# A change to a kernel

A Trainium2 kernel in Tile for eight cores. Each change is traced through the code before it is run; then its result is given, and at the end why.

## The reference

~~~python
import numpy as np
import jax
import jax.numpy as jnp
def _softmax(x, axis=-1):
    return jax.nn.softmax(x, axis=axis)
def _gelu(x):
    return jax.nn.gelu(x, approximate=True)
def _silu(x):
    return jax.nn.silu(x)
def _sigmoid(x):
    return jax.nn.sigmoid(x)
def _layernorm(x, axis=-1, eps=1e-05):
    m = jnp.mean(x, axis=axis, keepdims=True)
    v = jnp.var(x, axis=axis, keepdims=True)
    return (x - m) / jnp.sqrt(v + eps)
def _scatter_add(tgt, idx, src, axis=0):
    return tgt.at[idx].add(src)
def _segment_sum(src, seg, n):
    return jax.ops.segment_sum(src, seg, n)
kernel_name = 'mk_rec_standalone_d1_rec_r8_a2f685'
def setup_float32(seed: int=0):
    np.random.seed(seed)
    _w = jnp.asarray
    def _rec_inputs():
        import jax
        import jax.numpy as jnp
        _rk = jax.random.key(0)
        r_entity_idxs = jax.random.bernoulli(jax.random.fold_in(_rk, 1), 0.5, (1024, 12500)).astype(jnp.float32)
        return r_entity_idxs
    r_entity_idxs = _rec_inputs()
    def _L0_rec_setup():
        import jax, jax.numpy as jnp
        import numpy as np
        BATCH = 256
        N_ENTITIES = 12500
        LATENT = 128
        key = jax.random.key(0)
        k1, k2 = jax.random.split(key)
        entity_idxs = jax.random.randint(k1, (BATCH, N_ENTITIES), 0, 2).astype(jnp.float32)
        W = jax.random.normal(k2, (LATENT, N_ENTITIES), dtype=jnp.float32) * (1.0 / np.sqrt(N_ENTITIES))
        return {'entity_idxs': entity_idxs, 'W': W}
    _L0_rec_all = _L0_rec_setup()
    _L0_rec_in = {k: v for k, v in _L0_rec_all.items() if k in ('W',)}
    del _L0_rec_all
    return {'r_entity_idxs': r_entity_idxs, 'L0_rec_W': _L0_rec_in['W']}
def reference_float32(r_entity_idxs, L0_rec_W):
    import jax
    import jax.numpy as jnp
    def _L0_rec_ref(entity_idxs, W):
        import jax, jax.numpy as jnp
        import numpy as np
        BATCH = 256
        N_ENTITIES = 12500
        LATENT = 128
        entities = jnp.einsum('be,le->bl', entity_idxs, W)
        s = jnp.sum(entity_idxs, axis=1)
        s_safe = jnp.where(s != 0, s, 1.0)
        scale = jnp.where(s != 0, 1.0 / s_safe, 1.0)
        return entities * scale[:, None]
    y = _L0_rec_ref(r_entity_idxs, L0_rec_W)
    return y
_drawn_inputs = setup_float32
def setup_float32(seed=0):
    import zlib
    import numpy as np
    out = dict(_drawn_inputs(seed))
    spreads = {}
    factors = {}
    for name, (base, spread) in spreads.items():
        noise = np.random.default_rng([zlib.crc32(name.encode()), seed]).standard_normal(out[name].shape)
        drawn = base * np.exp(spread * noise) if base else spread * noise
        out[name] = jnp.asarray(drawn.astype(out[name].dtype))
    for name, factor in factors.items():
        out[name] = (out[name] * factor).astype(out[name].dtype)
    return out
def setup_inputs():
    return {k: jnp.asarray(v).astype(jnp.bfloat16) for k, v in setup_float32(0).items()}
def reference(**inputs):
    out = reference_float32(**{k: v.astype(jnp.float32) for k, v in inputs.items()})
    return jax.tree.map(lambda v: v.astype(jnp.bfloat16), out)
~~~

## The kernel

This version passes the check below.

~~~python
import concourse.bass as bass
from concourse import mybir
from concourse.libnrt import ArmIdentity
from concourse.masks import make_identity
from concourse.replica_groups import get_dma_mask_from_physical
BF = mybir.dt.bfloat16
F32 = mybir.dt.float32
U32 = mybir.dt.uint32
ALU = mybir.AluOpType
P = 128
E = 12500
CE = 1536
G = CE // 4
NB = 8
CB = G // 64
REM0 = 8 * CE
REM = E - REM0
LOADS = [(0, 4), (4, 8), (12, 4), (16, 4), (20, 4), (24, 4), (28, 4)]
POOL = {3: (2, 3), 4: (3,)}
NQ = 4
R1 = 5
R2 = NB - R1
HL = 64
TURN = (1, 0, 2, 3)
LEFT = {0: 7, 6: 5, 7: 6, **{k + 1: k for k in range(R1)}}
GROUPS = [list(range(8))]
PE_, ACT_, POOL_, SP_, DVE_ = (
    mybir.EngineType.PE,
    mybir.EngineType.Activation,
    mybir.EngineType.Pool,
    mybir.EngineType.SP,
    mybir.EngineType.DVE,
)
def input_shard_spec():
    return {}
def kernel(tc, ins, outs):
    nc = tc.nc
    x, w, out = ins["r_entity_idxs"], ins["L0_rec_W"], outs[0]
    phys_of = {a.logical: a.pa for a in (ArmIdentity(k, n=128) for k in range(128))}
    def mask(src, dst):
        return get_dma_mask_from_physical(phys_of[src].phys, phys_of[dst].phys)
    def units(dst, ranks):
        return sum(mask(dst - dst % 8 + q, dst).bit_count() for q in ranks)
    with (
        tc.tile_pool(name="sb", bufs=1) as sb,
        tc.tile_pool(name="ps", bufs=1, space=bass.MemoryType.PSUM) as ps,
        tc.manual_schedule(engines={PE_, ACT_, DVE_, POOL_, SP_}),
    ):
        ident = sb.tile([P, P], BF, name="ident")
        wst = sb.tile([P, 4, G], BF, name="wst")
        wtr = sb.tile([P, CB, P], U32, name="wtr")
        wt1 = sb.tile([P, CB, 2, 129], BF, name="wt1")
        xst = [
            sb.tile([P, n, G], BF, name=f"xst{h0}") for h0, n in LOADS
        ]
        def staged(k):
            for t, (h0, n) in zip(xst, LOADS):
                if h0 <= 4 * k < h0 + n:
                    return t[:].rearrange("p (h u) e -> p u h e", h=4)[:, k - h0 // 4]
        xtr = [sb.tile([P, CB, P], U32, name=f"xtr{k}") for k in range(NB)]
        xl = sb.tile([P, 256], BF, name="xl")
        wl = sb.tile([P, 256], BF, name="wl")
        xlt = sb.tile([P, 2, P], BF, name="xlt")
        wlt = sb.tile([P, 2, 129], BF, name="wlt")
        part = [sb.tile([P, 130], BF, name=f"part{k}") for k in range(R1)]
        recv1 = sb.tile([P, 9, 130], BF, name="recv1")
        recv2 = sb.tile([P, R2 - 1, 9, 130], BF, name="recv2")
        r7 = sb.tile([P, 2, 9, HL], BF, name="r7")
        got7 = sb.tile([P, 130], BF, name="got7")
        s7 = sb.tile([P, 9], F32, name="s7")
        ygat = sb.tile([P, NQ, P], BF, name="ygat")
        y1 = sb.tile([P, P], BF, name="y1")
        y2 = sb.tile([P, NB - NQ, P], BF, name="y2")
        gate = sb.tile([P, 2], BF, name="gate")
        small = sb.tile([P, 4, 2, 4], F32, name="small")
        part += [recv2[:, k, 7, :] for k in range(R2 - 1)]
        nc.vector.memset(wt1[:, :, :, 128:129], 1.0)
        nc.vector.memset(wlt[:, :, 128:129], 1.0)
        def rows(k, cols):
            if k < NQ:
                v = x[: NQ * P, cols].rearrange("(i h t) e -> t i h e", h=4, t=NQ)
                return v[TURN[k]]
            first = k - k % 2
            v = x[first * P : (first + 2) * P, cols]
            return v.rearrange("(h i t) e -> t i h e", h=4, t=2)[k % 2]
        def load_piece(eng, r, k, j, h):
            eng.dma_start(
                out=xst[j][:, 4 * k + h - LOADS[j][0], :],
                in_=rows(k, slice(r * CE, (r + 1) * CE))[:, h, :].rearrange(
                    "i (g e) -> g i e", g=4
                ),
            )
        def load(eng, r, dst, src, groups=range(4)):
            for g in groups:
                c = r * CE + g * G
                eng.dma_start(
                    out=dst[32 * g : 32 * g + 32, :, :],
                    in_=src(slice(c, c + G)),
                )
        def load_block(eng, r, j, groups=range(4)):
            load(eng, r, xst[j][:], lambda c: rows(LOADS[j][0] // 4, c), groups)
        def load_left(eng, k):
            v = rows(k, slice(E - 256, E))
            eng.dma_start(out=xl[:], in_=v.rearrange("i h e -> h i e"))
        def pair(cols):
            return x[: NQ * P, cols].rearrange("(i s u) e -> u i s e", s=8, u=2)[0]
        for arm in tc.SwitchCoreId([SP_, POOL_], n=128):
            r = arm.logical % 8
            for h in range(LOADS[0][1]):
                load_piece(nc.gpsimd, r, 0, 0, h)
            load_left(nc.gpsimd, LEFT[r])
            nc.gpsimd.dma_start(out=wl[:], in_=w[:, E - 256 : E])
            load(nc.sync, r, wst[:], lambda c: w[:, c].rearrange("(h i) e -> i h e", i=32))
            for j in range(1, len(LOADS) - 2):
                h0, n = LOADS[j]
                if n == 8:
                    load(nc.sync, r, xst[j][:], pair)
                else:
                    load_block(nc.sync, r, j, [g for g in range(4) if g not in POOL.get(j, ())])
            for h in range(4):
                load_piece(nc.sync, r, NB - 2, len(LOADS) - 2, h)
            for h in (1, 3):
                load_piece(nc.sync, r, NB - 1, len(LOADS) - 1, h)
        make_identity(nc, ident[:])
        def turn(dst, src, c0, c1):
            nc.vector.transpose(
                out=dst[:, c0:c1, :].rearrange("p c (h i) -> p h c i", i=32),
                in_=src[:, :, 64 * c0 : 64 * c1].bitcast(U32),
            )
        for c in range(0, CB, 2):
            turn(wtr[:], wst[:], c, c + 2)
            nc.scalar.copy(
                out=wt1[:, c : c + 2, :, 0:128].rearrange("p c t l -> p c l t"),
                in_=wtr[:, c : c + 2, :].bitcast(BF).rearrange("p c (l t) -> p c l t", t=2),
            )
        def keep_busy(acc, n):
            for _ in range(n):
                nc.tensor.matmul(
                    acc[:],
                    lhsT=wtr[:, CB - 1, 0:64].bitcast(BF),
                    rhs=wtr[:, CB - 2 : CB, :].bitcast(BF).rearrange("p c e -> p (c e)"),
                    start=True,
                    stop=True,
                )
        def evac(dst, acc):
            nc.scalar.copy(out=dst[:, 0:128], in_=acc[:, 0:128])
            nc.scalar.copy(out=dst.bitcast(F32)[:, 64:65], in_=acc[:, 128:129])
        def turns(k, sizes=(4,), cuts=((0, CB),)):
            t, h = staged(k), 0
            for q, n in enumerate(sizes):
                for c0, c1 in cuts if q == len(sizes) - 1 else [(0, CB)]:
                    turn(xtr[k][:, :, 32 * h : 32 * (h + n)], t[:, h : h + n, :], c0, c1)
                h += n
        def product(k, acc, l0=0, l1=129):
            xb = xtr[k][:].bitcast(BF).rearrange("p c (b t) -> p c t b", t=2)
            for c in range(CB):
                for t in range(2):
                    nc.tensor.matmul(
                        acc[:, 0 : l1 - l0],
                        lhsT=xb[:, c, t, :],
                        rhs=wt1[:, c, t, l0:l1],
                        start=(c == 0 and t == 0),
                        stop=(c == CB - 1 and t == 1),
                    )
        sizes = [128, REM - 128]
        accr = ps.tile([P, 512], F32, name="accr")
        tp = accr[:, 256:512].bitcast(BF).rearrange("p (q j e) -> p q j e", q=2, j=2)
        def left_turn():
            o = 256 - REM
            for q, sz in enumerate(sizes):
                for j, t in enumerate((xl, wl)):
                    nc.tensor.transpose(
                        tp[0:sz, q, j, :], t[:, o + q * P : o + q * P + sz], ident[:]
                    )
        def left_copy():
            for q, sz in enumerate(sizes):
                nc.scalar.copy(out=xlt[0:sz, q, :], in_=tp[0:sz, q, 0, :])
                nc.scalar.copy(out=wlt[0:sz, q, 0:128], in_=tp[0:sz, q, 1, :])
        def left():
            for q, sz in enumerate(sizes):
                nc.tensor.matmul(
                    accr[:, 0:129],
                    lhsT=xlt[0:sz, q, :],
                    rhs=wlt[0:sz, q, :],
                    start=q == 0,
                    stop=q == 1,
                )
            nc.scalar.copy(out=recv1[:, 8, :].bitcast(F32)[:, 64:65], in_=accr[:, 128:129])
            nc.scalar.copy(out=s7[:, 8:9], in_=accr[:, 128:129])
            evac(got7[:], accr)
            for b in range(2):
                nc.scalar.copy(out=r7[:, b, 8, :], in_=accr[:, HL * b : HL * b + HL])
        def fold(acc, srcs, n=P):
            for j, s in enumerate(srcs):
                nc.tensor.matmul(
                    acc[:, 0:n],
                    lhsT=ident[:],
                    rhs=s,
                    start=False,
                    stop=j == len(srcs) - 1,
                    skip_group_check=True,
                )
        def sums(got):
            return got.bitcast(F32)[..., 64]
        def divisor(sm, parts):
            nc.vector.reduce_sum(out=sm[:, :, 0], in_=parts, axis=mybir.AxisListType.X)
            nc.vector.scalar_tensor_tensor(
                out=sm[:, :, 1],
                in0=sm[:, :, 0],
                scalar=0.0,
                in1=sm[:, :, 0],
                op0=ALU.is_equal,
                op1=ALU.add,
            )
            nc.vector.reciprocal(out=sm[:, :, 2], in_=sm[:, :, 1])
        with tc.collective(
            replica_groups=GROUPS, shared_outs=[recv1[:], recv2[:], r7[:], s7[:], ygat[:], y2[:, 0, :]], sems=8
        ) as cc:
            s1, s3, own, s6, s7all, s7near, *s7far = cc.sems
            sent = [0] * 128
            def push(me, to, dst, src, sem):
                pa = phys_of[to]
                m = mask(me, to)
                sent[me] += m.bit_count()
                cc.remote_dma(
                    dst,
                    src,
                    remote_sem=sem,
                    local_sem=own,
                    dma_engine_mask=m,
                    pid=pa.pnc,
                    routing_id=pa.rid,
                )
            acc = [
                ps.tile([P, 512], F32, name=f"acc{k}", tag="acc", bufs=2)
                if k < R1
                else ps.tile([P, 512], F32, name=f"acc{k}")
                for k in range(NB)
            ]
            acc7 = [ps.tile([P, 512], F32, name="acc7b"), acc[NB - 1]]
            def row_block(k):
                if k:
                    turns(k)
                else:
                    turns(k, (1, 1, 1, 1), ((0, CB // 2), (CB // 2, CB)))
                product(k, acc[k])
                evac(part[k][:] if k < R1 else part[k], acc[k])
            def to_reducer(me, k):
                if me % 8 == k + 1:
                    nc.gpsimd.tensor_copy(recv1[:, k + 1, :], part[k][:])
                else:
                    push(me, me - me % 8 + k + 1, recv1[:, me % 8, :], part[k][:], s1)
            def peers(r):
                return [q for q in range(8) if q != r]
            keep_busy(acc[NB - 1], 4)
            row_block(0)
            row_block(1)
            for arm in tc.SwitchCoreId([POOL_], n=128):
                for j, groups in POOL.items():
                    load_block(nc.gpsimd, arm.logical % 8, j, groups)
                nc.gpsimd.tensor_copy(gate[:], part[1][:, 0:2])
                for h in (0, 2):
                    load_piece(nc.gpsimd, arm.logical % 8, NB - 1, len(LOADS) - 1, h)
            row_block(2)
            left_turn()
            row_block(3)
            left_copy()
            row_block(4)
            left()
            row_block(5)
            turns(6, (2, 2))
            product(6, acc[6])
            evac(part[6], acc[6])
            turns(7, (2, 2), ((0, 2), (2, 4), (4, CB)))
            product(7, acc7[1], HL, 129)
            product(7, acc7[0], 0, HL)
            nc.scalar.copy(out=s7[:, 7:8], in_=acc7[1][:, HL : HL + 1])
            for b in (1, 0):
                nc.scalar.copy(out=r7[:, b, 7, :], in_=acc7[b][:, 0:HL])
            def store(eng, k0, n, src):
                dst = out[k0 * P : (k0 + n) * P, :]
                eng.dma_start(
                    out=dst.rearrange("(i h t) l -> h i (t l)", h=4, t=n)
                    if k0 < NQ
                    else dst.rearrange("(p t) l -> p t l", t=n),
                    in_=src,
                )
            for arm in tc.SwitchCoreId([PE_, ACT_, DVE_, POOL_, SP_], n=128):
                me, r = arm.logical, arm.logical % 8
                base = me - r
                for k in (4, 0, 1, 2, 3, 5, 6):
                    if k < R1:
                        to_reducer(me, k)
                    elif r:
                        sem = s6 if k == 6 else s1
                        if LEFT[r] == k:
                            push(me, base, recv2[:, k - R1, 8, :], got7[:], sem)
                        push(me, base, recv2[:, k - R1, r - 1, :], part[k], sem)
                if r:
                    push(me, base, s7[:, r - 1 : r], s7[:, 7:8], s7all)
                    for b in (1, 0):
                        push(
                            me,
                            base,
                            r7[:, b, r - 1, :],
                            r7[:, b, 7, :],
                            s7far[b] if r > 3 else s7near,
                        )
                if 1 <= r <= R1:
                    cc.wait_inc(s1, units(me, peers(r)), acquire=[recv1[:, 0:8, :]])
                    sm = small[:, 0, 0:1, :]
                    divisor(sm, sums(recv1[:].rearrange("p (n r) e -> p n r e", n=1)))
                    fold(accr, [recv1[:, j, 0:128] for j in range(8)])
                    nc.scalar.mul(y1[:], accr[:, 0:128], sm[:, 0, 2:3])
                    push(
                        me, base, ygat[:, TURN[r - 1], :] if r <= NQ else y2[:, 0, :], y1[:], s3
                    )
                if not r:
                    got = [recv2[:, 0, 0:7, :], recv2[:, 0, 8, :]]
                    cc.wait_inc(s1, units(me, peers(0) + [6]), acquire=got)
                    fold(acc[5], [recv2[:, 0, j, 0:128] for j in (8, *range(7))])
                    sm = small[:, 0, 0:1, :]
                    divisor(sm, sums(recv2[:, 0:1]))
                    nc.scalar.mul(y2[:, 1, :], acc[5][:, 0:128], sm[:, 0, 2:3])
                    got = [recv2[:, 1, 0:7, :], recv2[:, 1, 8, :]]
                    cc.wait_inc(s6, units(me, peers(0) + [7]), acquire=got)
                    fold(acc[6], [recv2[:, 1, j, 0:128] for j in (8, *range(7))])
                    sm = small[:, 1, 0:1, :]
                    divisor(sm, sums(recv2[:, 1:2]))
                    nc.scalar.mul(y2[:, 2, :], acc[6][:, 0:128], sm[:, 0, 2:3])
                    cc.wait_inc(s7all, units(me, peers(0)), acquire=[s7[:, 0:7]])
                    sm = small[:, 2, 0:1, :]
                    divisor(sm, s7[:].rearrange("p (n r) -> p n r", n=1))
                    cc.wait_inc(s7near, 2 * units(me, [1, 2, 3]), acquire=[r7[:, :, 0:3, :]])
                    for b in (1, 0):
                        fold(acc7[b], [r7[:, b, j, :] for j in (8, 0, 1, 2)], HL)
                    for b in (1, 0):
                        cc.wait_inc(s7far[b], units(me, [4, 5, 6, 7]), acquire=[r7[:, b, 3:7, :]])
                        fold(acc7[b], [r7[:, b, j, :] for j in range(3, 7)], HL)
                    nc.scalar.mul(y2[:, 3, HL:P], acc7[1][:, 0:HL], sm[:, 0, 2:3])
                    nc.vector.tensor_scalar_mul(y2[:, 3, 0:HL], acc7[0][:, 0:HL], sm[:, 0, 2:3])
                    cc.wait_inc(s3, units(me, range(1, R1 + 1)), acquire=[ygat[:], y2[:, 0, :]])
                    store(nc.sync, 0, NQ, ygat[:])
                    store(nc.gpsimd, NQ, 2, y2[:, 0:2, :])
                    store(nc.sync, NQ + 2, 2, y2[:, 2:4, :])
                cc.wait_inc(own, sent[me], block_collective=True)
~~~

## The check

Each version is built for the chip and then run in the instruction-level simulator with its race detector on. The run must end, and the outputs must be finite and agree with the reference within bounds. A version can fail by a data race, a semaphore race, a deadlock, NaN or inf, wrong values, a read of memory that it has not written, or a refusal by the build. The simulator fills memory that was never written with NaN and refuses most reads of bytes that still belong to an earlier tile. Tile gives a tile its slot at its first write; tiles of one tag take their slots in the order in which the code first writes them, while other ready work may be reordered; a deadlock over slots is found when the kernel is built.

## Change 1, to the kernel above

~~~diff
--- before.py
+++ after.py
@@ -16,12 +16,11 @@
 REM0 = 8 * CE
 REM = E - REM0
 LOADS = [(0, 4), (4, 8), (12, 4), (16, 4), (20, 4), (24, 4), (28, 4)]
-POOL = {3: (2, 3), 4: (3,)}
-NQ = 4
+POOL = {3: (2, 3), 4: (2, 3)}
+QUADS = ((1, 0, 2, 5), (3, 4, 6, 7))
 R1 = 5
 R2 = NB - R1
 HL = 64
-TURN = (1, 0, 2, 3)
 LEFT = {0: 7, 6: 5, 7: 6, **{k + 1: k for k in range(R1)}}
 GROUPS = [list(range(8))]
 PE_, ACT_, POOL_, SP_, DVE_ = (
@@ -68,21 +67,19 @@
         r7 = sb.tile([P, 2, 9, HL], BF, name="r7")
         got7 = sb.tile([P, 130], BF, name="got7")
         s7 = sb.tile([P, 9], F32, name="s7")
-        ygat = sb.tile([P, NQ, P], BF, name="ygat")
+        y = [sb.tile([P, 4, P], BF, name=f"y{q}") for q in range(2)]
         y1 = sb.tile([P, P], BF, name="y1")
-        y2 = sb.tile([P, NB - NQ, P], BF, name="y2")
         gate = sb.tile([P, 2], BF, name="gate")
         small = sb.tile([P, 4, 2, 4], F32, name="small")
         part += [recv2[:, k, 7, :] for k in range(R2 - 1)]
         nc.vector.memset(wt1[:, :, :, 128:129], 1.0)
         nc.vector.memset(wlt[:, :, 128:129], 1.0)
+        def place(k):
+            return next((q, b.index(k)) for q, b in enumerate(QUADS) if k in b)
         def rows(k, cols):
-            if k < NQ:
-                v = x[: NQ * P, cols].rearrange("(i h t) e -> t i h e", h=4, t=NQ)
-                return v[TURN[k]]
-            first = k - k % 2
-            v = x[first * P : (first + 2) * P, cols]
-            return v.rearrange("(h i t) e -> t i h e", h=4, t=2)[k % 2]
+            q, t = place(k)
+            v = x[4 * q * P : 4 * (q + 1) * P, cols]
+            return v.rearrange("(i h t) e -> t i h e", h=4, t=4)[t]
         def load_piece(eng, r, k, j, h):
             eng.dma_start(
                 out=xst[j][:, 4 * k + h - LOADS[j][0], :],
@@ -100,10 +97,11 @@
         def load_block(eng, r, j, groups=range(4)):
             load(eng, r, xst[j][:], lambda c: rows(LOADS[j][0] // 4, c), groups)
         def load_left(eng, k):
-            v = rows(k, slice(E - 256, E))
-            eng.dma_start(out=xl[:], in_=v.rearrange("i h e -> h i e"))
+            q, t = place(k)
+            v = x[4 * q * P : 4 * (q + 1) * P, E - 256 : E]
+            eng.dma_start(out=xl[:], in_=v.rearrange("(p t) e -> t p e", t=4)[t])
         def pair(cols):
-            return x[: NQ * P, cols].rearrange("(i s u) e -> u i s e", s=8, u=2)[0]
+            return x[: 4 * P, cols].rearrange("(i s u) e -> u i s e", s=8, u=2)[0]
         for arm in tc.SwitchCoreId([SP_, POOL_], n=128):
             r = arm.logical % 8
             for h in range(LOADS[0][1]):
@@ -124,11 +122,11 @@
         make_identity(nc, ident[:])
         def turn(dst, src, c0, c1):
             nc.vector.transpose(
-                out=dst[:, c0:c1, :].rearrange("p c (h i) -> p h c i", i=32),
+                out=dst[:, :, c0:c1, :],
                 in_=src[:, :, 64 * c0 : 64 * c1].bitcast(U32),
             )
         for c in range(0, CB, 2):
-            turn(wtr[:], wst[:], c, c + 2)
+            turn(wtr[:].rearrange("p c (h i) -> p h c i", h=4), wst[:], c, c + 2)
             nc.scalar.copy(
                 out=wt1[:, c : c + 2, :, 0:128].rearrange("p c t l -> p c l t"),
                 in_=wtr[:, c : c + 2, :].bitcast(BF).rearrange("p c (l t) -> p c l t", t=2),
@@ -146,10 +144,10 @@
             nc.scalar.copy(out=dst[:, 0:128], in_=acc[:, 0:128])
             nc.scalar.copy(out=dst.bitcast(F32)[:, 64:65], in_=acc[:, 128:129])
         def turns(k, sizes=(4,), cuts=((0, CB),)):
-            t, h = staged(k), 0
+            t, h, dst = staged(k), 0, xtr[k][:].rearrange("p c (i h) -> p h c i", h=4)
             for q, n in enumerate(sizes):
                 for c0, c1 in cuts if q == len(sizes) - 1 else [(0, CB)]:
-                    turn(xtr[k][:, :, 32 * h : 32 * (h + n)], t[:, h : h + n, :], c0, c1)
+                    turn(dst[:, h : h + n], t[:, h : h + n, :], c0, c1)
                 h += n
         def product(k, acc, l0=0, l1=129):
             xb = xtr[k][:].bitcast(BF).rearrange("p c (b t) -> p c t b", t=2)
@@ -214,9 +212,9 @@
             )
             nc.vector.reciprocal(out=sm[:, :, 2], in_=sm[:, :, 1])
         with tc.collective(
-            replica_groups=GROUPS, shared_outs=[recv1[:], recv2[:], r7[:], s7[:], ygat[:], y2[:, 0, :]], sems=8
+            replica_groups=GROUPS, shared_outs=[recv1[:], recv2[:], r7[:], s7[:], y[0][:], y[1][:]], sems=8
         ) as cc:
-            s1, s3, own, s6, s7all, s7near, *s7far = cc.sems
+            s1, s3a, s3b, own, s6, s7near, *s7far = cc.sems
             sent = [0] * 128
             def push(me, to, dst, src, sem):
                 pa = phys_of[to]
@@ -277,13 +275,13 @@
             nc.scalar.copy(out=s7[:, 7:8], in_=acc7[1][:, HL : HL + 1])
             for b in (1, 0):
                 nc.scalar.copy(out=r7[:, b, 7, :], in_=acc7[b][:, 0:HL])
-            def store(eng, k0, n, src):
-                dst = out[k0 * P : (k0 + n) * P, :]
-                eng.dma_start(
-                    out=dst.rearrange("(i h t) l -> h i (t l)", h=4, t=n)
-                    if k0 < NQ
-                    else dst.rearrange("(p t) l -> p t l", t=n),
-                    in_=src,
+            def y_of(k):
+                q, t = place(k)
+                return y[q][:, t, :]
+            def store(q):
+                nc.sync.dma_start(
+                    out=out[4 * q * P : 4 * (q + 1) * P, :].rearrange("(p t) l -> p t l", t=4),
+                    in_=y[q][:],
                 )
             for arm in tc.SwitchCoreId([PE_, ACT_, DVE_, POOL_, SP_], n=128):
                 me, r = arm.logical, arm.logical % 8
@@ -297,50 +295,49 @@
                             push(me, base, recv2[:, k - R1, 8, :], got7[:], sem)
                         push(me, base, recv2[:, k - R1, r - 1, :], part[k], sem)
                 if r:
-                    push(me, base, s7[:, r - 1 : r], s7[:, 7:8], s7all)
+                    sem7 = s7far if r > 3 else [s7near, s7near]
+                    push(me, base, s7[:, r - 1 : r], s7[:, 7:8], sem7[1])
                     for b in (1, 0):
-                        push(
-                            me,
-                            base,
-                            r7[:, b, r - 1, :],
-                            r7[:, b, 7, :],
-                            s7far[b] if r > 3 else s7near,
-                        )
+                        push(me, base, r7[:, b, r - 1, :], r7[:, b, 7, :], sem7[b])
                 if 1 <= r <= R1:
                     cc.wait_inc(s1, units(me, peers(r)), acquire=[recv1[:, 0:8, :]])
                     sm = small[:, 0, 0:1, :]
                     divisor(sm, sums(recv1[:].rearrange("p (n r) e -> p n r e", n=1)))
                     fold(accr, [recv1[:, j, 0:128] for j in range(8)])
                     nc.scalar.mul(y1[:], accr[:, 0:128], sm[:, 0, 2:3])
-                    push(
-                        me, base, ygat[:, TURN[r - 1], :] if r <= NQ else y2[:, 0, :], y1[:], s3
-                    )
+                    push(me, base, y_of(r - 1), y1[:], s3b if r > 3 else s3a)
                 if not r:
                     got = [recv2[:, 0, 0:7, :], recv2[:, 0, 8, :]]
                     cc.wait_inc(s1, units(me, peers(0) + [6]), acquire=got)
                     fold(acc[5], [recv2[:, 0, j, 0:128] for j in (8, *range(7))])
                     sm = small[:, 0, 0:1, :]
                     divisor(sm, sums(recv2[:, 0:1]))
-                    nc.scalar.mul(y2[:, 1, :], acc[5][:, 0:128], sm[:, 0, 2:3])
+                    nc.scalar.mul(y_of(5), acc[5][:, 0:128], sm[:, 0, 2:3])
+                    cc.wait_inc(
+                        s7near,
+                        3 * units(me, [1, 2, 3]),
+                        acquire=[r7[:, :, 0:3, :], s7[:, 0:3]],
+                    )
+                    for b in (1, 0):
+                        fold(acc7[b], [r7[:, b, j, :] for j in (8, 0, 1, 2)], HL)
                     got = [recv2[:, 1, 0:7, :], recv2[:, 1, 8, :]]
                     cc.wait_inc(s6, units(me, peers(0) + [7]), acquire=got)
                     fold(acc[6], [recv2[:, 1, j, 0:128] for j in (8, *range(7))])
                     sm = small[:, 1, 0:1, :]
                     divisor(sm, sums(recv2[:, 1:2]))
-                    nc.scalar.mul(y2[:, 2, :], acc[6][:, 0:128], sm[:, 0, 2:3])
-                    cc.wait_inc(s7all, units(me, peers(0)), acquire=[s7[:, 0:7]])
+                    nc.scalar.mul(y_of(6), acc[6][:, 0:128], sm[:, 0, 2:3])
                     sm = small[:, 2, 0:1, :]
-                    divisor(sm, s7[:].rearrange("p (n r) -> p n r", n=1))
-                    cc.wait_inc(s7near, 2 * units(me, [1, 2, 3]), acquire=[r7[:, :, 0:3, :]])
                     for b in (1, 0):
-                        fold(acc7[b], [r7[:, b, j, :] for j in (8, 0, 1, 2)], HL)
-                    for b in (1, 0):
-                        cc.wait_inc(s7far[b], units(me, [4, 5, 6, 7]), acquire=[r7[:, b, 3:7, :]])
+                        far = [r7[:, b, 3:7, :]] + ([s7[:, 3:7]] if b else [])
+                        cc.wait_inc(s7far[b], (b + 1) * units(me, [4, 5, 6, 7]), acquire=far)
+                        if b:
+                            divisor(sm, s7[:].rearrange("p (n r) -> p n r", n=1))
                         fold(acc7[b], [r7[:, b, j, :] for j in range(3, 7)], HL)
-                    nc.scalar.mul(y2[:, 3, HL:P], acc7[1][:, 0:HL], sm[:, 0, 2:3])
-                    nc.vector.tensor_scalar_mul(y2[:, 3, 0:HL], acc7[0][:, 0:HL], sm[:, 0, 2:3])
-                    cc.wait_inc(s3, units(me, range(1, R1 + 1)), acquire=[ygat[:], y2[:, 0, :]])
-                    store(nc.sync, 0, NQ, ygat[:])
-                    store(nc.gpsimd, NQ, 2, y2[:, 0:2, :])
-                    store(nc.sync, NQ + 2, 2, y2[:, 2:4, :])
+                    nc.scalar.mul(y_of(7)[:, HL:P], acc7[1][:, 0:HL], sm[:, 0, 2:3])
+                    nc.vector.tensor_scalar_mul(y_of(7)[:, 0:HL], acc7[0][:, 0:HL], sm[:, 0, 2:3])
+                    near = [y_of(k) for k in range(3)]
+                    cc.wait_inc(s3a, units(me, [1, 2, 3]), acquire=near)
+                    store(0)
+                    cc.wait_inc(s3b, units(me, range(4, R1 + 1)), acquire=[y[1][:, 0:2, :]])
+                    store(1)
                 cc.wait_inc(own, sent[me], block_collective=True)
~~~

### Trace

1. The diff in order.
   - Constants: `POOL[4]` becomes `(2, 3)`, and `QUADS` replaces `NQ` and `TURN`.
   - Tiles: `ygat` and `y2` go, and `y = [sb.tile([P, 4, P], BF, name=f"y{q}") for q in range(2)]` comes in. `y1` stays.
   - `place`, `rows`, `load_left`, `pair`: row order of `x`.
   - `turn`/`turns`: the output view is passed in, and `xtr` columns become `(i h)`.
   - Collective: `shared_outs` takes `y[0]` and `y[1]`. Semaphores: `s3` splits into `s3a`/`s3b`, and `s7all` goes.
   - `y_of` is new and `store` is rewritten. Pushes of `s7`, `r7` and `y1` change semaphores.
   - Rank 0's waits and folds are reordered, with two stores instead of three.

2. Row order. `place(1)=(0,0)`, `place(0)=(0,1)`, `place(2)=(0,2)`, `place(5)=(0,3)`, and blocks 3, 4, 6, 7 give `(1,0..3)`. `rows` reads x row 512q+16i+4h+t.
   - Does `pair` still agree for blocks 1 and 2? It reads 16i+2s with s=2h+u, so 16i+4h+2u. Block 1 is u=0 (t=0) and block 2 is u=1 (t=2). It agrees.
   - `turns` now puts (i,h) at column b=4i+h, so the row is 512q+4b+t. `store` writes `"(p t) l -> p t l"`, row 4p+t with p=b.
   - `load_left` puts row 4p+t on partition p, the same b. First, middle and last blocks (0, 3, 7) all line up.

3. Is the new transpose output legal? It has free dims h (step 1), c (step 128), i (step 4, 32 long): three free dims, as many as the former h, c, i. Types remain U32 in SBUF. Sizes `(1,1,1,1)` and `(2,2)` slice h, and the cuts slice c, so every column is still written before `product`. For `wtr` the `(h i)` view is passed in, giving the former elements. The step of 16 bytes costs speed only.

4. Loads. With `POOL[4]=(2, 3)` SP loads groups 0, 1 of `xst20` and Pool loads 2, 3. Together they cover 128 partitions, each once.

5. Semaphore counts at rank 0. Eight sems unpack as six names plus `s7far` of two.
   - `s7near`: ranks 1, 2, 3 each push `s7`, `r7` b=1 and `r7` b=0, three per rank, awaited with `3 * units(me, [1, 2, 3])`.
   - `s7far[1]`: ranks 4 to 7 push `s7` and `r7` b=1, two per rank; the wait is `(b + 1)` = 2 times. `s7far[0]`: one each, and 1 times is awaited.
   - `s3a`: ranks 1, 2, 3. `s3b`: ranks 4, 5, matching `range(4, R1 + 1)`.
   Each wait demands the entire total of its semaphore, so no part of it can stand in for another.

6. Does the divisor of block 7 read sums that have arrived? It runs at b=1, after `s7near` (`s7[:, 0:3]`) and `s7far[1]` (`s7[:, 3:7]`). Columns 7 and 8 are local copies. It precedes both final multiplications. The earlier folds into `acc7` touch banks other than `acc[6]`, and the same engine still adds all nine partials.

7. Output slots. Remote pushes land at `y[0][:, 1]`, `y[0][:, 0]`, `y[0][:, 2]`, `y[1][:, 0]`, `y[1][:, 1]` for ranks 1 to 5. Rank 0 writes `y[0][:, 3]`, `y[1][:, 2]`, `y[1][:, 3]`. These are disjoint, and both `store` calls come after the writes and waits that fill them.

8. Pool tags of the new tiles. The list yields names `"y0"` and `"y1"`. The next line is `y1 = sb.tile([P, P], BF, name="y1")`. Do the two share a tag? Neither passes `tag=`. In the passing code `xst` and `part` are built in list comprehensions with separate `name=` values, no tag, and a pool of `bufs=1`, yet all members live together; `acc` needs an explicit `tag="acc"` to share. So the default tag follows the name. Tiles with one tag share the pool's slots, and `"sb"` has one per tag. `y[1]` (1024 bytes per partition) and `y1` (256 bytes) therefore contend for one slot.

9. Can the two take turns in it? Run the uses.
   - `shared_outs=[..., y[1][:]]` names `y[1]` at the entry of the collective, before any write of `y1`.
   - In arm 0, `nc.scalar.mul(y_of(6), ...)` writes `y[1][:, 2, :]`, and `store(1)` reads it.
   - In arm 4, `nc.scalar.mul(y1[:], accr[:, 0:128], ...)` is the first write of `y1`; it needs the slot, so it needs the release of `y[1]`.
   - That release comes after every accessor of `y[1]`. In arm 4 the instruction `push(me, base, y_of(r - 1), y1[:], s3b ...)` names `y[1][:, 0, :]` as destination and `y1` as source. Arm 8 writes and stores `y[1]` again.
   So `y1`'s first write waits for a release that waits for a push reading `y1`, which follows that write. The cycle closes inside arm 4 alone.

10. Does the opposite order of first writes escape? If `y1` had the slot first, its release would depend on arm 4's push, which itself addresses `y[1]`, needing the slot already given. Both tiles are live in one instruction, so a single slot cannot serve them. Nor do the disjoint arms help: arms 4 and 5 each use both tiles. In the former code the names were `ygat`, `y1`, `y2`, all different, so this contention is new.

11. Remaining operands. `y_of(7)` halves are written by ScalarE and VectorE from PSUM into SBUF bf16, both legal. SBUF grows by nothing, since `y` has the bytes of `ygat` plus `y2`. Rank arithmetic of `own` still counts through `sent`.

12. Weighing. Layout, counts and waits trace clean. The name `"y1"` used twice in a one-slot pool is certain on every schedule and is met while slots are assigned, before any execution. The printed lines do not state how the builder treats a repeated name as such; a refusal of the name or a stale-slot access would be the lesser alternatives. The expected first failure is a slot deadlock reported at the build.

Verdict before the run: it deadlocks (chance of passing: 8 in 100).

### Result

The version deadlocked.

~~~text
concourse.bass_interp.DeadlockException: Deadlock detected!
Tile y1_137 (needed by I-4855, InstActivation from kernel.py::307) is waiting for a slot of tag 'y1' (without tag= or offset=, a tile's tag is its name) of pool 'sb' (bufs=1); all of that tag's slots are held by y1_136.
If the tiles on a line above must be live at the same time, raise bufs= for their tag or give some of them another tag.
Core 0, ins I-4856, InstRemoteDMAHostgenTriggerAnt from kernel.py::223 deadlocked waiting for instruction I-4855, InstActivation from kernel.py::307 to complete in instruction I-4856
Core 0, ins I-4857, InstRemoteWaitInc from kernel.py::343 deadlocked waiting for instruction I-4856, InstRemoteDMAHostgenTriggerAnt from kernel.py::223 to start in instruction I-4857
Core 0 deadlocked waiting for tile slot y1_137 (space=SB, bytes=131072, tag=Some("y1_sb_95")) in instruction I-4855
~~~

## Trying a fix

Steps 8 to 10 found this fault: tile y1_137, the scaled block of `nc.scalar.mul(y1[:], ...)` in I-4855, needs the only slot of tag 'y1' in pool 'sb', held by y1_136, the list's second tile, while the push I-4856 names both. The f-string name needs another stem.

~~~diff
--- before.py
+++ after.py
@@ -68,5 +68,5 @@
         got7 = sb.tile([P, 130], BF, name="got7")
         s7 = sb.tile([P, 9], F32, name="s7")
-        y = [sb.tile([P, 4, P], BF, name=f"y{q}") for q in range(2)]
+        y = [sb.tile([P, 4, P], BF, name=f"ygat{q}") for q in range(2)]
         y1 = sb.tile([P, P], BF, name="y1")
         gate = sb.tile([P, 2], BF, name="gate")
~~~

The names `ygat0` and `ygat1` occur nowhere else, so `y1` keeps a slot to itself and the cycle has no slot to wait for. Pool `sb` now holds both tiles, 256 bytes per partition more than with sharing, the same total as the kernel before the change. The open risk is a fault that the deadlock hid, in the merged waits of `s7near` and `s7far` or the new row order; the trace found those sound. Chance of passing: 85 in 100.

The patched version passed the check.

The pass confirms that the shared tag was the fault and that no second one lay behind it in the check; the patched version was not run on a chip. Renaming cures the fault, adds no order and gives up nothing of the change.

## Why change 1 failed

The rule that decides is printed in the message: a tile given neither `tag=` nor `offset=` takes its name as its tag, and a tag with `bufs=1` has one slot. Before the change `ygat`, `y1` and `y2` were three literal names, hence three slots.

The wait shows at arm 4's activation, the first write of `y1` in the code. That wait cannot end: in arms 4 and 5 one push reads `y1` and addresses `y[1]`, so both tiles must be live at once.

On a chip. The build stops while the instructions are being ordered, so no program exists and nothing reaches a chip.

The trace in hindsight. The forecast of the trace was right, and for the real cause. Steps 8 and 9 decided it.

One clause is false: step 1 says that the pushes of `r7` change semaphores, but `sem7[b]` is `s7far[b]` for ranks above 3 and `s7near` for the others, as before; only the pushes of `s7` and `y1` change. The verdict does not rest on it. Recounted, the three pushes per rank on `s7near`, the factor of two on `s7far[1]`, and 1024 against 256 bytes per partition agree with the code; the message's 131072 bytes equal 128 times 1024, the larger tile of the tag.

Step 8 inferred the tag rule from the list-built tiles, and the message states it. Step 12's doubt, a refused name or a stale-slot access, is settled: the wait for the slot came. The clean findings on layout and counts are supported by the patched version, which keeps those lines and passes.

To carry over. When a change names tiles by an f-string, write out every name produced and compare it with the other names and tags of that pool, since an untagged tile's tag is its name. For any match, check whether more of the tiles must be live at once than the tag has slots. With one slot, an instruction that uses both tiles is enough for that, and so is a use of the earlier tile that has to wait for the first write of the later one.
